# A change to a kernel

A Trainium2 kernel in raw Bass. Each change is traced through the code before it is run; then its result is given, and at the end why.

## The kernel

This version passes the check below. Parts that the changes do not touch are left out, as marked.

~~~python
import concourse.bass as bass
from concourse import mybir
from contextlib import ExitStack
F32 = mybir.dt.float32
F32R = mybir.dt.float32r
U8 = mybir.dt.uint8
ACT = mybir.ActivationFunctionType
ALU = mybir.AluOpType
AX = mybir.AxisListType
P = 128
BIG = 2.0 ** 100
LAG = 3
SPLIT_AT = 2
RECIPROCAL_PARTS = 4
FIRST_TURN = """S0 Q0 A10 S1 K0 A11 Q1 A12 S2 V0 P0 D L0 S3 A0 M0.0.0 M0.1.0 S4 K1 E0 L1 S5 K2 A1 E1 A2 E2 A3 L2 M0.0.1
                E3 K3 F L3 A4 M1.0.0 A5 S6 V1 S7 M1.1.0 O0.0 S8 M0.1.1 M0.0.3 A6 P1 M0.0.2 M0.1.2 M0.1.3 S9 S10 M1.0.2
                V2 A7 M1.1.2 O0.1 M1.0.1 S11 M1.0.3 M1.1.1 M1.1.3 N A8 O1.0 V3 S12 A9 R O1.1 H""".split()
ODD_TURN = """S0 Q0 K0 A10 S1 P0 Q1 L0 K1 S2 M0.0.0 A11 S3 A12 L1 M0.1.0 K2 D M1.0.0 S4 S5 L2 A0 K3 A1 E0 V4 E1 L3 A2
              A3 M0.0.1 S6 M0.0.2 M0.1.1 M0.0.3 M0.1.3 S7 M0.1.2 S8 M1.1.0 A4 M1.0.1 A5 V5 M1.1.1 M1.0.3 M1.0.2 S9 A6
              M1.1.2 M1.1.3 E2 E3 S10 V6 S11 A7 A8 N R F S12 A9 P1""".split()
EVEN_TURN = """S0 Q0 Q1 K0 K1 S1 K2 L0 P0 A10 L1 L2 A11 A12 S2 M0.0.0 A0 D E0 E1 V0 S3 V1 V2 M0.1.0 M0.0.1 M1.0.0 S4 K3
               A1 P1 M0.0.2 L3 S5 S6 M0.1.1 M0.1.2 A2 S7 M1.0.1 M1.0.2 M0.0.3 A3 M1.1.1 M0.1.3 S8 S9 M1.1.2 M1.1.0 A4
               A5 E2 E3 M1.0.3 V3 A6 M1.1.3 A7 S10 S11 A8 F N R A9 S12""".split()
LAST_BUT_ONE_TURN = """S0 A10 X K0 S1 A11 Q0 Q1 K1 B L0 K2 A12 L1 A0 L2 S2 S3 M0.0.0 D M0.1.0 Y A1 K3 A2 M0.0.1 L3 S4 S5 A3
                       M0.0.3 M0.0.2 S6 M0.1.3 M1.0.0 M0.1.2 S7 S8 M1.0.2 M1.1.0 A4 S9 M0.1.1 M1.0.1 M1.1.1 S10 S11 P0 M1.0.3
                       A5 M1.1.2 M1.1.3 S12 N A6 E0 P1 E1 E2 E3 A7 A8 R F A9 Z""".split()
LAST_TURN = """S0 T0 U0 T1 T2 S1 W0 W1 U1 T3 U2 A10 A11 A12 S2 U3 T4 C U4 A0 G0 I K0 K1 Q0 D Q1 S3 L0 G1 L1 V0 M0.0.0
               M0.1.0 A1 M0.0.1 E0 S4 K2 M1.0.0 L2 S5 P0 A2 E1 A3 K3 L3 G2 M0.1.1 G3 M0.0.3 M0.0.2 V1 E2 S6 M1.1.0 S7
               M0.1.3 A4 E3 S8 V2 M1.0.1 M1.1.1 A5 M0.1.2 S9 M1.0.3 V3 M1.0.2 S10 M1.1.2 M1.1.3 A6 A7 S11 V4 N F V5 P1
               R V6 A8 S12 A9""".split()
def attention_order(pairs, tiles):
    turns = {0: FIRST_TURN, pairs - 2: LAST_BUT_ONE_TURN, pairs - 1: LAST_TURN}
    order = []
    for j in range(pairs):
        ahead_before, before = (0, j - 1) if j else (-1, pairs - 1)
        ahead_next, following = (0, j + 1) if j + 1 < pairs else (1, 0)
        for word in turns.get(j, ODD_TURN if j % 2 else EVEN_TURN):
            kind, numbers = word[0], tuple(int(n) for n in word[1:].split(".") if n)
            if kind in "XYZBCITUWG":
                order.append((1, (kind,) + numbers))
# ... lines 41 to 54 left out
def cross_attention_kernel(nc, x, media, media_mask, ln_q_g, ln_q_b, Wq, Wkv, Wo, attn_gate,
                           ln_ff_g, ln_ff_b, W1, W2, ff_gate, W_mem, W_gate, b_gate, norm_w, out):
    BATCH, TOK, DIM = x.shape
    KEYS, MED = media.shape[1:]
    INNER = Wq.shape[1]
    FF = W1.shape[1]
    HD = 64
    PAIRS = INNER // (2 * HD)
    QT = TOK // P
    DT = DIM // P
    FT = FF // P
    KT = -(-KEYS // P)
    TAIL = KEYS - (KT - 1) * P
    GROUPS = -(-KT // 2)
    KPAD = KEYS + KEYS % 2
    assert QT == 2 and DT == 2 and MED == P and TOK == 256 and KT % 2 == 1
    CHUNKS = [(0, 402), (402, 802), (802, 1202), (1202, KPAD)]
    NCH = len(CHUNKS)
    PRING = 4
    LN_EPS, RMS_EPS = 1e-5, 1e-6
    Q_SCALE = HD ** -0.5
    L1_SCALE = float(DIM) ** -0.5
    MASK_ROW, ONE_ROW, KX = 64, 96, 97
    TURN = 3
    TUNITS = -(-KT // TURN)
    NG, NT = PAIRS * GROUPS, PAIRS * KT
    SBANKS, ABANKS = 2, 4
    BODY = attention_order(PAIRS, KT)
    assert (PAIRS, KT, GROUPS, NCH, TUNITS) == (8, 13, 7, 4, 5)
    FIRST = [key for key in BODY if key[0] == 1]
    LAST = [key for key in BODY if key[0] == 0]
    COUNTED = {"aux_full": "KVMRTWGC", "act_aux": "VRWG", "dve_aux": "LMUC", "k_hi": "K", "t_hi": "T", "q_hi": "Q",
               "q_lo": "P", "m4_ready": "N", "negm_ready": "N", "q_scale_ready": "B", "z_ready": "Z",
               "var_ready": "X", "rstd_ready": "Y", "mask_row_ready": "I"}
    EMPTIED_BY = {"K": "L", "T": "U"}
    def counts(name, order):
        some = [x for x in order if x[1][0] in COUNTED[name]]
        return {x: n + 1 for n, x in enumerate(some)}
    IN_FIRST, IN_BODY = ({n: counts(n, order) for n in COUNTED} for order in (FIRST, BODY))
    def count(name, ahead, item):
        per, before = len(IN_BODY[name]), len(IN_FIRST[name])
        if ahead or (0, item) in IN_BODY[name]:
            return before + IN_BODY[name][(ahead, item)], per
        return before + IN_BODY[name][(1, item)] - per, per
    def aux_bank(ahead, item):
        return (count("aux_full", ahead, item)[0] - 1) % ABANKS
    AUX_BEFORE = {}
# ... lines 102 to 104 left out
        for n, key in enumerate(some):
            if n >= ABANKS and (order is FIRST or n >= len(IN_FIRST["aux_full"])):
                AUX_BEFORE[order is FIRST, key] = some[n - ABANKS]
    assert len(IN_BODY["aux_full"]) % ABANKS == 0, len(IN_BODY["aux_full"])
    assert all(IN_BODY[n][x] - len(IN_BODY[n]) + len(IN_FIRST[n]) == k
               for n in COUNTED for x, k in IN_FIRST[n].items())
    def acc_count(n):
        if n < 0:
            return acc_count(n + NG) - NG
        j, g = divmod(n, GROUPS)
        return j * GROUPS + (1 if g <= 1 else g if g < GROUPS - 1 else GROUPS)
    x_v = x.rearrange("b (t p) d -> b p t d", p=P)
    out_v = out.rearrange("b (t p) d -> b p t d", p=P)
    media_full = media[:, 0:(KT - 1) * P, :].rearrange("b (t p) e -> b p t e", p=P)
    media_tail = media[:, (KT - 1) * P:KEYS, :]
    LANES = 2
    assert BATCH % LANES == 0
    with ExitStack() as ctx:
        phase = ExitStack()
        def sb(name, shape, dt=F32):
            return ctx.enter_context(nc.sbuf_tensor(name, shape, dt))
        def ph(name, shape, dt=F32):
            return phase.enter_context(nc.sbuf_tensor(name, shape, dt))
        def sem(name):
            return ctx.enter_context(nc.semaphore(name))
        ident = sb("ident", [P, P])
        ones = sb("ones", [P, P])
        mhalf = sb("mhalf", [P, QT])
        norms = sb("norms", [P, 4, DT])
        gates = sb("gates", [P, 2])
        xs = sb("xs", [P, BATCH, QT, DIM])
        stat = sb("stat", [P, LANES, QT, 6])
        mv = sb("mv", [P, LANES, QT, 2])
        var = sb("var", [P, LANES, QT])
        rstd = sb("rstd", [P, LANES, QT])
        nat0 = sb("nat0", [P, KT, MED])
        kk = ph("kk", [P, 2, 2, 2, KPAD], F32R)
        wk_hi, wk_lo = ph("wk_hi", [P, INNER], F32R), ph("wk_lo", [P, INNER], F32R)
        wv_hi, wv_lo = ph("wv_hi", [P, INNER], F32R), ph("wv_lo", [P, INNER], F32R)
        wo = ph("wo", [P, PAIRS, DIM])
        wq = ph("wq", [P, DT, INNER])
        normrows = ph("normrows", [4 * DT, P])
        mt_hi, mt_lo = ph("mt_hi", [MED, KPAD], F32R), ph("mt_lo", [MED, KPAD], F32R)
        mask8 = ph("mask8", [P, KEYS], U8)
        msum = ph("msum", [P, 4])
        qs = ph("qs", [P, 1])
        z = ph("z", [P, QT, DIM])
        zt = ph("zt", [P, DT, TOK])
        qf = ph("qf", [P, PAIRS, TOK])
        ot = ph("ot", [P, PAIRS, TOK])
        qh = ph("qh", [P, 2, 2 * TOK], F32R)
        qm = ph("qm", [KX, 2 * TOK], F32R)
        ql = ph("ql", [KX, 2, 2 * TOK], F32R)
        v = ph("v", [P, 2, KT, 2 * P])
        pe_ring = ph("p_ring", [P, PRING, 1024])
        stage = pe_ring[:, :, :].rearrange("p a b -> p (a b)")
        raw_kv = stage[:, 0:2 * INNER]
        acc = ph("acc", [P, 1024])
        mx = ph("mx", [P, 4, NCH])
        m4 = ph("m4", [P, 4])
        negm = ph("negm", [P, 4])
        rec = ph("rec", [P, TOK])
        phase.close()
        w1 = ph("w1", [P, DT, FF])
        raw_wg = ph("raw_wg", [P, DT, 2 * DIM])
        wm = ph("wm", [P, DT, MED])
        bgate = ph("bgate", [1, DIM])
        wg = ph("wg", [P, 2 * DT, DIM])
        wmt = ph("wmt", [MED, DIM])
        w2 = ph("w2", [P, FT, DIM])
        normw = ph("normw", [P, DIM])
        nat1 = ph("nat1", [P, KT, MED])
        nats = [nat0, nat1]
        def lanes(name, shape, dt=F32):
            return [ph(f"{name}{lane}", shape, dt) for lane in range(LANES)]
        mts_hi, mts_lo = lanes("t_mt_hi", [MED, KPAD], F32R), lanes("t_mt_lo", [MED, KPAD], F32R)
        zs = lanes("t_z", [P, QT, DIM])
        zts = lanes("t_zt", [P, DT, TOK])
        gts = lanes("t_gelu", [P, FT, TOK])
        x2s = lanes("t_x2", [P, QT, DIM])
        gms_hi, gms_lo = lanes("t_gm_hi", [MED, TOK], F32R), lanes("t_gm_lo", [MED, TOK], F32R)
        p1s = lanes("t_p1", [P, QT, KPAD])
        pts = lanes("t_pt", [P, KT, TOK])
        uts = lanes("t_u", [MED, TOK])
        cxs = lanes("t_cx", [P, QT, DIM])
        cts = lanes("t_ct", [P, DT, TOK])
        gate_s = lanes("t_gate", [P, QT, DIM])
        fuseds = lanes("t_fused", [P, QT, DIM])
        squares = lanes("t_square", [P, QT, DIM])
        ress = lanes("t_res", [P, QT, DIM])
        l1top = lanes("t_top", [P, 2])
        l1max = lanes("t_max", [P, QT])
        l1den = lanes("t_den", [P, QT])
        l1rec = lanes("t_rec", [P, QT])
        l1sum = lanes("t_sum", [P, QT])
        ctx.enter_context(phase)
        psum = ctx.enter_context(nc.psum_tensor("psum", [P, 4096], F32))
        score_bank, aux, o_bank = ([psum[:, 512 * i:512 * (i + 1)] for i in some]
                                   for some in (range(0, SBANKS), range(SBANKS, 6), range(6, 8)))
        wide = psum[:, 0:2048]
        side = [psum[:, 512 * i:512 * (i + 1)] for i in (4, 5)]
        lane_psum = [psum[:, 2048 * lane:2048 * (lane + 1)] for lane in range(LANES)]
        lane_bank = [[lane_psum[lane][:, 512 * i:512 * (i + 1)] for i in range(4)] for lane in range(LANES)]
        NAMES = """norms_in norms_psum norms_ready kv_in wq_in weights_in consts identity slot1_rows kv_hi kv_split gates_ready
            gate_weights_in wmt_psum wmt_ready late_weights_in
            x0_in x_in media_in mask_in mask_rows0 mask_rows1 mask_row_ready q_scale_ready var_ready rstd_ready z_ready
            t_hi q_hi q_lo aux_full act_aux dve_aux k_hi m4_ready negm_ready s_full p_ready av_done acc_done
            den_full rec_ready norm_done attn_proj x1_ready dve_step tail_step""".split()
        LANE_NAMES = """media_in media_t_psum media_hi media_lo pad_ready var_ready rstd_ready z_ready zt_psum zt_ready
            ff1_psum gelu_ready ff2_psum x2_ready x2t_psum x2t_ready gm_psum gm_hi_ready gm_lo_ready l1_scores
            l1_max l1_exp pt_psum pt_act pt_dve u_psum u_ready ctx_psum ctx_ready ct_psum ct_ready gate_psum
            gate_ready fused_ready square_ready ssq_ready rms_ready out_ready out_stored""".split()
        S = {n: sem("s_" + n) for n in NAMES}
        S.update({(n, lane): sem(f"s_{n}_{lane}") for n in LANE_NAMES for lane in range(LANES)})
        DVE_STEPS = 5
        TAIL_STEPS = 7 * LANES
        START = {"mask_rows0": 16, "mask_rows1": 16, "den_full": 1, "norm_done": 2, "x1_ready": 1, "s_full": 1,
                 "p_ready": SBANKS, "av_done": PRING, "acc_done": PRING + 1}
        START.update({(n, lane): by for n, by in (("u_psum", 1), ("gate_ready", 1), ("out_stored", 16))
                      for lane in range(LANES)})
        def need(eng, name, b, per, k):
            eng.wait_ge(S[name], b * per + (k + START.get(name, 0)))
        def need_item(eng, name, b, ahead, item, back=0):
            value, per = count(name, ahead, item)
            twice = 2 if name == "k_hi" else 1
            need(eng, name, b, twice * per, twice * value - back)
        def emptied(eng, b, ahead, item):
            kind = EMPTIED_BY.get(item[0], item[0])
            need_item(eng, "dve_aux" if kind in COUNTED["dve_aux"] else "act_aux", b, ahead, (kind,) + item[1:])
        def split_mm(dst, parts):
            for n, (a, m) in enumerate(parts):
                mm = nc.tensor.matmul(dst, a, m, start=(n == 0), stop=(n == len(parts) - 1))
            return mm
        def rows_of(t):
            return P if t < KT - 1 else TAIL
        def turned(u):
            return u * TURN * P, min((u + 1) * TURN * P, KEYS)
        block = ctx.enter_context(nc.Block())
        @block.sync
        def _(sp):
            for name, value in START.items():
                sp.sem_inc(S[name], value)
            sp.dma_start(xs[:, 0, :, :], x_v[0, :, :, :]).then_inc(S["x0_in"], 16)
            sp.dma_start(nat0[:, 0:KT - 1, :], media_full[0, :, :, :]).then_inc(S["media_in"], 16)
# ... lines 249 to 254 left out
            sp.dma_start(wq[:, :, :], Wq.rearrange("(t p) n -> p t n", p=P)).then_inc(S["wq_in"], 16)
            for dst, src in (
                (wo[:, :, :], Wo.rearrange("(t p) n -> p t n", p=P)),
                (gates[:, 0:1], attn_gate.rearrange("(a n) -> a n", a=1).broadcast_to([P, 1])),
                (gates[:, 1:2], ff_gate.rearrange("(a n) -> a n", a=1).broadcast_to([P, 1])),
            ):
                sp.dma_start(dst, src).then_inc(S["weights_in"], 16)
            for i in range(1, BATCH):
                sp.dma_start(xs[:, i, :, :], x_v[i, :, :, :]).then_inc(S["x_in"], 16)
            def copy_mask_row(slot, h):
                sp.dma_start(kk[MASK_ROW:MASK_ROW + 1, 1, slot, h, 0:KEYS].bitcast(F32),
                             kk[MASK_ROW:MASK_ROW + 1, 1, 0, 0, 0:KEYS].bitcast(F32))\
                    .then_inc(S[f"mask_rows{slot}"], 16)
# ... lines 268 to 284 left out
            need(sp, "s_full", BATCH, NT, 0)
            for dst, src in (
                (raw_wg[:, :, :], W_gate.rearrange("(t p) n -> p t n", p=P)),
                (wm[:, :, :], W_mem.rearrange("(t p) n -> p t n", p=P)),
                (bgate[:, :], b_gate.rearrange("(a n) -> a n", a=1)),
            ):
                sp.dma_start(dst, src).then_inc(S["gate_weights_in"], 16)
            for dst, src in (
                (w1[:, :, :], W1.rearrange("(t p) n -> p t n", p=P)),
                (w2[:, :, :], W2.rearrange("(t p) n -> p t n", p=P)),
                (normw[:, :], norm_w.rearrange("(a n) -> a n", a=1).broadcast_to([P, DIM])),
            ):
                sp.dma_start(dst, src).then_inc(S["late_weights_in"], 16)
            with sp.Fori(0, BATCH // LANES) as it:
                for lane in range(LANES):
# ... lines 300 to 310 left out
        def _(pool):
            nc.gpsimd.memset(ident[:, :], 0.0).then_inc(S["identity"], 1)
            pool.wait_ge(S["identity"], 1)
            nc.gpsimd.affine_select(out=ident[:, :], in_=ident[:, :], compare_op=ALU.not_equal, fill=1.0,
                                    base=0, pattern=[[-1, P]], channel_multiplier=1).then_inc(S["identity"], 1)
            nc.gpsimd.memset(mhalf[:, :], -0.5).then_inc(S["identity"], 1)
            pool.wait_ge(S["identity"], 3)
            nc.gpsimd.memset(kk[ONE_ROW:ONE_ROW + 1, 1, 0, :, :].bitcast(F32), 1.0).then_inc(S["identity"], 1)
            def reciprocal_root(lane, done):
                nc.gpsimd.tensor_tensor(rstd[:, lane, :], var[:, lane, :], mhalf[:, :], ALU.pow).then_inc(S[done], 1)
            def sums(b, next_batch):
                for j in range(PAIRS):
                    n0 = j * GROUPS
                    need(pool, "p_ready", b, NT, j * KT + 4)
                    need(pool, "den_full", b, PAIRS, j)
                    nc.gpsimd.tensor_tensor(acc[:, :], pe_ring[:, n0 % PRING, :], pe_ring[:, (n0 + 1) % PRING, :],
                                            ALU.add).then_inc(S["acc_done"], 1)
                    if next_batch and j == PAIRS - 2:
                        need(pool, "var_ready", b, 1, 2)
                        reciprocal_root(0, "rstd_ready")
                    for g in range(2, GROUPS - 1):
                        need(pool, "p_ready", b, NT, j * KT + 2 * g + 2)
                        need(pool, "acc_done", b, NG, n0 + g - 1)
                        nc.gpsimd.tensor_tensor(acc[:, :], acc[:, :], pe_ring[:, (n0 + g) % PRING, :],
                                                ALU.add).then_inc(S["acc_done"], 1)
                    need(pool, "acc_done", b, NG, n0 + GROUPS - 2)
                    nc.gpsimd.tensor_tensor(acc[:, 0:512], acc[:, 0:512], acc[:, 512:1024],
                                            ALU.add).then_inc(S["acc_done"], 1)
                    need(pool, "p_ready", b, NT, (j + 1) * KT)
                    need(pool, "acc_done", b, NG, n0 + GROUPS - 1)
                    nc.gpsimd.tensor_tensor(acc[0:TAIL, 0:512], acc[0:TAIL, 0:512],
                                            pe_ring[0:TAIL, (n0 + GROUPS - 1) % PRING, 0:512],
                                            ALU.add).then_inc(S["acc_done"], 1)
            pool.wait_ge(S["identity"], 4)
            pool.wait_ge(S["var_ready"], 1)
            reciprocal_root(0, "rstd_ready")
            pool.wait_ge(S["rstd_ready"], 1)
            nc.gpsimd.memset(kk[HD:ONE_ROW, 1, 1, :, :].bitcast(F32), 0.0).then_inc(S["slot1_rows"], 1)
            pool.wait_ge(S["slot1_rows"], 1)
            nc.gpsimd.memset(kk[MASK_ROW:MASK_ROW + 1, 1, 1, :, KEYS:KPAD].bitcast(F32), -BIG)\
                .then_inc(S["slot1_rows"], 1)
            nc.gpsimd.memset(kk[ONE_ROW:ONE_ROW + 1, 1, 1, :, :].bitcast(F32), 1.0).then_inc(S["slot1_rows"], 1)
            pool.wait_ge(S["slot1_rows"], 3)
            with pool.Fori(0, BATCH - 1) as b:
                sums(b, True)
            sums(BATCH - 1, False)
            with pool.Fori(0, BATCH // LANES) as it:
                for lane in range(LANES):
                    need(pool, ("var_ready", lane), it, 1, 1)
                    reciprocal_root(lane, ("rstd_ready", lane))
                for lane in range(LANES):
                    need(pool, ("ssq_ready", lane), it, 1, 1)
                    reciprocal_root(lane, ("rms_ready", lane))
        @block.scalar
        def _(act):
            def attention(b, order):
                for ahead, item in order:
# ... lines 368 to 377 left out
                    if kind in COUNTED["aux_full"] and kind not in "MC":
                        need_item(act, "aux_full", b, ahead, item)
                        bank = aux[aux_bank(ahead, item)]
                    if kind == "T":
                        c0, c1 = turned(j)
                        nc.scalar.copy(mt_hi[:, c0:c1], bank[:, 0:c1 - c0]).then_inc(S["t_hi"], 1)
                    elif kind == "W":
                        nc.scalar.activation(zt[:, j, :], bank[:, 0:TOK], ACT.Identity,
                                             scale=norms[:, 0, j:j + 1], bias=norms[:, 1, j:j + 1])\
                            .then_inc(S["act_aux"], 1)
                    elif kind == "G":
                        if j == 0:
                            need_item(act, "dve_aux", b, ahead, ("C",))
                        if order is not FIRST:
                            need_item(act, "q_lo", b, 0, ("P", 2 * j + 1, 1))
                        nc.scalar.activation(qf[:, 2 * j:2 * j + 2, :], bank.rearrange("p (a q) -> p a q", a=2),
                                             ACT.Copy, scale=qs[:, 0:1]).then_inc(S["act_aux"], 1)
                    elif kind == "K":
# ... lines 396 to 399 left out
                        for h in range(2):
                            src = bank[h * HD:(h + 1) * HD, 0:c1 - c0]
                            nc.scalar.copy(kk[0:HD, :, j % 2, h, c0:c1],
                                           src.unsqueeze(1).broadcast_to([HD, 2, c1 - c0])).then_inc(S["k_hi"], 1)
                    elif kind == "V":
                        u = item[2]
# ... lines 406 to 409 left out
                        nc.scalar.copy(v[0:n, j % 2, 2 * u:2 * u + w, :],
                                       bank[0:n, 0:w * 256].rearrange("p (t n) -> p t n", t=w))\
                            .then_inc(S["act_aux"], 1)
                    elif kind == "R":
                        nc.scalar.copy(ql[ONE_ROW:ONE_ROW + 1, j % 2, :], bank[ONE_ROW:ONE_ROW + 1, :])\
                            .then_inc(S["act_aux"], 1)
                    elif kind == "S":
# ... lines 417 to 433 left out
            nc.scalar.copy(wmt[:, :], side[0][:, 0:DIM]).then_inc(S["wmt_ready"], 1)
            need(act, "x1_ready", BATCH, 1, 0)
            with act.Fori(0, BATCH // LANES) as it:
                for lane in range(LANES):
# ... lines 438 to 460 left out
                    nc.scalar.activation(gms_hi[lane][:, :], lane_bank[lane][3][:, 0:TOK], ACT.Copy, scale=L1_SCALE)\
                        .then_inc(S["gm_hi_ready", lane], 1)
                for t in range(QT):
                    for lane in range(LANES):
                        need(act, ("l1_max", lane), it, QT, t + 1)
                        nc.scalar.activation(p1s[lane][:, t, 0:KEYS], lane_psum[lane][:, 0:KEYS], ACT.Exp,
                                             bias=l1max[lane][:, t:t + 1],
                                             accum_out=l1den[lane][:, t:t + 1]).then_inc(S["l1_exp", lane], 1)
                for lane in range(LANES):
                    for u in range(0, GROUPS, 2):
                        need(act, ("pt_psum", lane), it, GROUPS, u + 1)
                        r = rows_of(2 * u)
                        w = 2 if 2 * u + 1 < KT else 1
                        nc.scalar.copy(pts[lane][0:r, 2 * u:2 * u + w, :],
                                       lane_bank[lane][u % 4][0:r, 0:w * TOK].rearrange("p (t q) -> p t q", t=w))\
                            .then_inc(S["pt_act", lane], 1)
                for lane in range(LANES):
                    need(act, ("u_psum", lane), it, 1, 1)
                    nc.scalar.copy(uts[lane][:, :], lane_bank[lane][3][:, 0:TOK]).then_inc(S["u_ready", lane], 1)
                for lane in range(LANES):
                    need(act, ("ct_psum", lane), it, 1, 1)
                    nc.scalar.copy(cts[lane][:, :, :], lane_bank[lane][2].rearrange("p (t q) -> p t q", t=DT))\
                        .then_inc(S["ct_ready", lane], 1)
                for lane in range(LANES):
                    need(act, ("gate_psum", lane), it, 1, 1)
                    nc.scalar.activation(gate_s[lane][:, :, :], lane_bank[lane][3].rearrange("p (t d) -> p t d", t=QT),
                                         ACT.Tanh, scale=0.5).then_inc(S["gate_ready", lane], 1)
                for lane in range(LANES):
                    need(act, ("fused_ready", lane), it, 1, 1)
                    for t in range(QT):
                        last = nc.scalar.activation(squares[lane][:, t, :], fuseds[lane][:, t, :], ACT.Square,
                                                    accum_out=l1sum[lane][:, t:t + 1])
                    last.then_inc(S["square_ready", lane], 1)
        @block.vector
        def _(dve):
            steps = [0]
            nc.vector.memset(ones[:, :], 1.0)
            nc.vector.memset(kk[HD:ONE_ROW, 1, 0, :, :].bitcast(F32), 0.0)
            nc.vector.memset(qm[HD:KX, :].bitcast(F32), 0.0)
            nc.vector.memset(ql[HD:KX, :, :].bitcast(F32), 0.0)
            nc.vector.memset(mt_hi[:, KEYS:KPAD].bitcast(F32), 0.0)
            nc.vector.memset(mt_lo[:, KEYS:KPAD].bitcast(F32), 0.0).then_inc(S["dve_step"], 1)
            dve.wait_ge(S["dve_step"], 1)
            nc.vector.memset(kk[MASK_ROW:MASK_ROW + 1, 1, 0, :, KEYS:KPAD].bitcast(F32), -BIG)
            nc.vector.memset(qm[MASK_ROW:MASK_ROW + 1, :].bitcast(F32), 1.0)
            nc.vector.memset(ql[MASK_ROW:MASK_ROW + 1, :, :].bitcast(F32), 1.0).then_inc(S["consts"], 1)
            dve.wait_ge(S["x0_in"], 16)
            def attention(b, order):
                steps[0] = 0
                def step(instruction):
                    steps[0] += 1
                    instruction.then_inc(S["dve_step"], 1)
                    dve.wait_ge(S["dve_step"], b * DVE_STEPS + (DVE_STEPS + steps[0] + 1))
                for ahead, item in order:
                    kind, j = item[0], None if len(item) == 1 else item[1]
                    if order is FIRST and item == ("T", SPLIT_AT):
                        for i, (lo, hi) in enumerate(((wk_lo, wk_hi), (wv_lo, wv_hi))):
                            dve.wait_ge(S["kv_hi"], i + 1)
                            nc.vector.tensor_tensor(lo[:, :], raw_kv[:, i * INNER:(i + 1) * INNER],
                                                    hi[:, :].bitcast(F32), ALU.subtract).then_inc(S["kv_split"], 1)
                    if kind == "X":
                        for t in range(QT):
                            last = nc.vector.bn_stats(stat[:, 0, t, :], xs[:, b + 1, t, :])
                        step(last)
                        nc.vector.memset(var[:, 0, :], 0.0)
                        for t in range(QT):
                            last = nc.vector.bn_aggr(mv[:, 0, t, :], stat[:, 0, t, :])
                        step(last)
                        nc.vector.tensor_scalar(var[:, 0, :], mv[:, 0, :, 1], LN_EPS, None, ALU.add)\
                            .then_inc(S["var_ready"], 1)
                    elif kind == "Z":
                        need(dve, "rstd_ready", b, 1, 2)
                        for t in range(QT):
# ... lines 534 to 562 left out
                    elif kind == "Q":
                        h, s = item[2], j % 2
                        if h == 0:
# ... lines 566 to 568 left out
                            if order is not FIRST or j:
                                before = (ahead, j - 1) if j else (0, PAIRS - 1)
                                need_item(dve, "dve_aux", b, before[0], ("M", before[1], 1, 1, NCH - 1))
                        src = qf[h * HD:(h + 1) * HD, j, :]
                        cols = slice(h * TOK, (h + 1) * TOK)
                        nc.vector.tensor_copy(qh[0:HD, s, cols], src)
                        nc.vector.tensor_copy(qh[HD:P, s, cols], src)
                        nc.vector.tensor_copy(qm[0:HD, cols], src).then_inc(S["q_hi"], 1)
                    elif kind == "P":
                        h, s = item[2], j % 2
                        need_item(dve, "q_hi", b, ahead, ("Q", j, h))
                        part = slice(h * HD, (h + 1) * HD)
                        cols = slice(h * TOK, (h + 1) * TOK)
                        nc.vector.tensor_tensor(ql[0:HD, s, cols], qf[part, j, :], qh[part, s, cols].bitcast(F32),
                                                ALU.subtract).then_inc(S["q_lo"], 1)
                    elif kind == "L":
                        c0, c1 = CHUNKS[item[2]]
                        keys = ("K",) + item[1:]
                        bank, s = aux[aux_bank(ahead, keys)], j % 2
                        for h in range(2):
                            need_item(dve, "k_hi", b, ahead, keys, 1 - h)
                            last = nc.vector.tensor_tensor(kk[HD:P, 0, s, h, c0:c1], bank[h * HD:(h + 1) * HD, 0:c1 - c0],
                                                           kk[0:HD, 0, s, h, c0:c1].bitcast(F32), ALU.subtract)
                        last.then_inc(S["dve_aux"], 1)
# ... lines 593 to 603 left out
                    elif kind == "E":
                        i, w = item[2], TOK // RECIPROCAL_PARTS
                        if i == 0:
                            need(dve, "norm_done", b, PAIRS, j)
                            need(dve, "den_full", b, PAIRS, j + 1)
                        nc.vector.reciprocal(rec[:, i * w:(i + 1) * w], o_bank[j % 2][:, TOK + i * w:TOK + (i + 1) * w])\
                            .then_inc(S["rec_ready"], 1)
                    elif kind == "F":
                        need(dve, "rec_ready", b, PAIRS * RECIPROCAL_PARTS, (j + 1) * RECIPROCAL_PARTS)
                        nc.vector.tensor_tensor(ot[:, j, :], o_bank[j % 2][:, 0:TOK], rec[:, :], ALU.mult)\
                            .then_inc(S["norm_done"], 1)
                    elif kind == "H":
                        need(dve, "attn_proj", b, 1, 1)
                        for t in range(QT):
                            last = nc.vector.scalar_tensor_tensor(
                                xs[:, b, t, :], o_bank[1][:, t * DIM:(t + 1) * DIM], gates[:, 0:1],
                                xs[:, b, t, :], ALU.mult, ALU.add)
                        last.then_inc(S["x1_ready"], 1)
                assert steps[0] in (0, DVE_STEPS), steps[0]
            attention(-1, FIRST)
# ... lines 624 to 627 left out
            attention(BATCH - 1, LAST)
            need(dve, "x1_ready", BATCH, 1, 0)
            for lane in range(LANES):
                nc.vector.memset(mts_hi[lane][:, KEYS:KPAD].bitcast(F32), 0.0)
                nc.vector.memset(mts_lo[lane][:, KEYS:KPAD].bitcast(F32), 0.0).then_inc(S["pad_ready", lane], 1)
            with dve.Fori(0, BATCH // LANES) as it:
                steps[0] = 0
                def step(instruction):
                    steps[0] += 1
                    instruction.then_inc(S["tail_step"], 1)
                    dve.wait_ge(S["tail_step"], it * TAIL_STEPS + steps[0])
                for lane in range(LANES):
                    for t in range(QT):
# ... lines 641 to 682 left out
                    for u in range(1, GROUPS, 2):
                        need(dve, ("pt_psum", lane), it, GROUPS, u + 1)
                        nc.vector.tensor_copy(pts[lane][:, 2 * u:2 * u + 2, :],
                                              lane_bank[lane][u % 4].rearrange("p (t q) -> p t q", t=2))\
                            .then_inc(S["pt_dve", lane], 1)
                for lane in range(LANES):
                    need(dve, ("l1_exp", lane), it, QT, QT)
                    step(nc.vector.reciprocal(l1rec[lane][:, :], l1den[lane][:, :]))
                    need(dve, ("ctx_psum", lane), it, 1, 1)
                    for t in range(QT):
                        last = nc.vector.tensor_scalar(cxs[lane][:, t, :], lane_bank[lane][1][:, t * DIM:(t + 1) * DIM],
                                                       l1rec[lane][:, t:t + 1], None, ALU.mult)
                    last.then_inc(S["ctx_ready", lane], 1)
                for lane in range(LANES):
                    gate, fused = gate_s[lane][:, :, :], fuseds[lane][:, :, :]
                    need(dve, ("gate_ready", lane), it, 1, 1)
                    step(nc.vector.tensor_scalar(gate, gate, 0.5, 0.5, ALU.mult, ALU.add))
                    step(nc.vector.tensor_tensor(fused, gate, cxs[lane][:, :, :], ALU.mult))
                    nc.vector.tensor_tensor(fused, fused, x2s[lane][:, :, :], ALU.add).then_inc(S["fused_ready", lane], 1)
                for lane in range(LANES):
                    need(dve, ("square_ready", lane), it, 1, 1)
                    nc.vector.tensor_scalar(var[:, lane, :], l1sum[lane][:, :], 1.0 / DIM, RMS_EPS, ALU.mult, ALU.add)\
                        .then_inc(S["ssq_ready", lane], 1)
                for lane in range(LANES):
                    need(dve, ("rms_ready", lane), it, 1, 1)
                    if lane == 0:
                        dve.wait_ge(S["late_weights_in"], 16 * 3)
                    need(dve, ("out_stored", lane), it, 16, 0)
                    for t in range(QT):
                        nc.vector.scalar_tensor_tensor(ress[lane][:, t, :], fuseds[lane][:, t, :],
                                                       rstd[:, lane, t:t + 1], normw[:, :],
                                                       ALU.mult, ALU.mult).then_inc(S["out_ready", lane], 1)
            assert steps[0] == TAIL_STEPS, steps[0]
        @block.tensor
        def _(pe):
            mm = nc.tensor.matmul
            pe.wait_ge(S["identity"], 3)
            def transpose_tokens(dst, src):
                for t in range(DT):
                    for q in range(QT):
                        last = nc.tensor.transpose(dst[:, t * TOK + q * P:t * TOK + (q + 1) * P],
                                                   src[:, q, t * P:(t + 1) * P], ident[:, :])
                return last
            def attention(b, order):
                for ahead, item in order:
                    kind, j = item[0], None if len(item) == 1 else item[1]
                    if order is FIRST and item == ("K", 0, 0):
                        pe.wait_ge(S["kv_split"], 2)
                    if order is FIRST and item == ("W", 0):
                        pe.wait_ge(S["norms_in"], 16 * 4)
                        nc.tensor.transpose(o_bank[1][:, 0:4 * DT], normrows[:, :], ident[0:4 * DT, 0:4 * DT])\
                            .then_inc(S["norms_psum"], 1)
                    if order is FIRST and item == ("G", 0):
                        pe.wait_ge(S["wq_in"], 16)
                    if kind in COUNTED["aux_full"]:
                        bank = aux[aux_bank(ahead, item)]
                        if (order is FIRST, (ahead, item)) in AUX_BEFORE:
                            emptied(pe, b, *AUX_BEFORE[order is FIRST, (ahead, item)])
                    if kind == "T":
                        if j == 0:
                            need(pe, "media_in", b, 32, 64)
                        for i, t in enumerate(range(TURN * j, min(TURN * (j + 1), KT))):
                            r = rows_of(t)
                            last = nc.tensor.transpose(bank[:, i * P:i * P + r], nat0[0:r, t, :], ident[0:r, 0:r])
                        last.then_inc(S["aux_full"], 1)
                    elif kind == "W":
                        need(pe, "z_ready", b, 1, 2)
                        for q in range(QT):
                            last = nc.tensor.transpose(bank[:, q * P:(q + 1) * P], z[:, q, j * P:(j + 1) * P], ident[:, :])
                        last.then_inc(S["aux_full"], 1)
                    elif kind == "C":
                        need(pe, "q_scale_ready", b, 1, 2)
                        mm(bank[:, 0:1], ones[MASK_ROW:MASK_ROW + 1, :], msum[MASK_ROW:MASK_ROW + 1, 2:3],
                           start=True, stop=True).then_inc(S["aux_full"], 1)
                    elif kind == "G":
                        need_item(pe, "act_aux", b, ahead, ("W", DT - 1))
                        for i in range(2):
                            c0 = (2 * j + i) * P
                            for t in range(DT):
                                last = mm(bank[:, i * TOK:(i + 1) * TOK], wq[:, t, c0:c0 + P], zt[:, t, :],
                                          start=(t == 0), stop=(t == DT - 1))
                        last.then_inc(S["aux_full"], 1)
                    elif kind == "K":
# ... lines 766 to 768 left out
                        w = slice(j * P, (j + 1) * P)
                        split_mm(bank[:, 0:c1 - c0], [(wk_hi[:, w], mt_hi[:, c0:c1]), (wk_hi[:, w], mt_lo[:, c0:c1]),
                                                      (wk_lo[:, w], mt_hi[:, c0:c1])]).then_inc(S["aux_full"], 1)
                    elif kind == "V":
                        w = slice(j * 256, (j + 1) * 256)
                        for i, t in enumerate(range(2 * item[2], min(2 * item[2] + 2, KT))):
                            r = rows_of(t)
                            k = slice(t * P, t * P + r)
                            last = split_mm(bank[0:r, i * 256:(i + 1) * 256],
                                            [(mt_hi[:, k], wv_hi[:, w]), (mt_hi[:, k], wv_lo[:, w]),
                                             (mt_lo[:, k], wv_hi[:, w])])
                        last.then_inc(S["aux_full"], 1)
                    elif kind == "M":
# ... lines 782 to 789 left out
                        q0 = h * TOK + t * P
                        mm(bank[:, 0:c1 - c0], qm[:, q0:q0 + P], kk[0:KX, 1, j % 2, h, c0:c1],
                           start=True, stop=True).then_inc(S["aux_full"], 1)
                    elif kind == "R":
                        need_item(pe, "negm_ready", b, ahead, ("N", j))
                        for i in range(4):
                            last = mm(bank[ONE_ROW:ONE_ROW + 1, i * P:(i + 1) * P], negm[:, i:i + 1], ident[:, :],
                                      start=True, stop=True)
                        last.then_inc(S["aux_full"], 1)
                    elif kind == "S":
# ... lines 800 to 808 left out
                        for h in range(2):
                            q = slice(h * TOK, (h + 1) * TOK)
                            dst = score_bank[m % SBANKS][0:r, q]
                            mm(dst, kk[:, 0, s, h, k], qh[:, s, q], start=True, stop=False)
                            last = mm(dst, kk[0:KX, 1, s, h, k], ql[:, s, q], start=False, stop=True)
                        last.then_inc(S["s_full"], 1)
                    elif kind == "A":
# ... lines 816 to 820 left out
                        if t == 0:
                            if j == 1:
                                need(pe, "x1_ready", b, 1, ahead)
                            else:
                                need(pe, "norm_done", b, PAIRS, jj - 1)
                            need_item(pe, "act_aux", b, ahead, ("V", j // 2, GROUPS - 1))
                        r = rows_of(t)
                        for h in range(2):
                            d0 = (j % 2) * P + h * HD
                            last = mm(o_bank[s][h * HD:(h + 1) * HD, 0:TOK], v[0:r, (j // 2) % 2, t, d0:d0 + HD],
                                      pe_ring[0:r, n % PRING, i * 512 + h * TOK:i * 512 + (h + 1) * TOK],
                                      start=(t == 0), stop=(t == KT - 1))
                        if i == 1 or t == KT - 1:
                            last.then_inc(S["av_done"], 1)
                    elif kind == "D":
# ... lines 836 to 845 left out
                        for h in range(2):
                            last = mm(o_bank[j % 2][h * HD:(h + 1) * HD, TOK:2 * TOK], ones[:, 0:HD],
                                      acc[:, h * TOK:(h + 1) * TOK], start=True, stop=True)
                        last.then_inc(S["den_full"], 1)
                    elif kind == "O":
                        t, part = item[1:]
                        if t == 0 and part == 0:
                            need(pe, "norm_done", b, PAIRS, PAIRS)
                        for i in range(part * PAIRS // 2, (part + 1) * PAIRS // 2):
                            last = mm(o_bank[1][:, t * DIM:(t + 1) * DIM], ot[:, i, t * P:(t + 1) * P], wo[:, i, :],
                                      start=(i == 0), stop=(i == PAIRS - 1))
                        if t == QT - 1 and part == 1:
                            last.then_inc(S["attn_proj"], 1)
            attention(-1, FIRST)
            pe.wait_ge(S["weights_in"], 16 * 3)
# ... lines 861 to 863 left out
            pe.wait_ge(S["wmt_ready"], 1)
            need(pe, "x1_ready", BATCH, 1, 0)
            with pe.Fori(0, BATCH // LANES) as it:
                for lane in range(LANES):
# ... lines 868 to 880 left out
                for lane in range(LANES):
                    need(pe, ("zt_ready", lane), it, 1, 1)
                    for f in range(FT):
                        if f == FT // 2:
                            need(pe, ("media_lo", lane), it, 2, 2)
                        for t in range(DT):
                            last = mm(lane_psum[lane][:, f * TOK:(f + 1) * TOK], w1[:, t, f * P:(f + 1) * P],
                                      zts[lane][:, t, :], start=(t == 0), stop=(t == DT - 1))
                        if f % 4 == 3:
                            last.then_inc(S["ff1_psum", lane], 1)
                for lane in range(LANES):
                    for t in range(QT):
                        for f in range(FT):
                            if t == 0 and f % 4 == 0:
                                need(pe, ("gelu_ready", lane), it, 2, f // 4 + 1)
                            last = mm(lane_bank[lane][t][:, 0:DIM], gts[lane][:, f, t * P:(t + 1) * P],
                                      w2[:, f, :], start=(f == 0), stop=(f == FT - 1))
                        last.then_inc(S["ff2_psum", lane], 1)
# ... lines 899 to 901 left out
                for lane in range(LANES):
                    need(pe, ("x2t_ready", lane), it, 1, 1)
                    for t in range(DT):
                        last = mm(lane_bank[lane][3][:, 0:TOK], wm[:, t, :], zts[lane][:, t, :],
                                  start=(t == 0), stop=(t == DT - 1))
                    last.then_inc(S["gm_psum", lane], 1)
# ... lines 908 to 935 left out
                for lane in range(LANES):
                    need(pe, ("pt_act", lane), it, GROUPS // 2 + 1, GROUPS // 2 + 1)
                    need(pe, ("pt_dve", lane), it, GROUPS // 2, GROUPS // 2)
                    for t in range(KT):
                        r = rows_of(t)
                        last = mm(lane_bank[lane][3][:, 0:TOK], nats[lane][0:r, t, :], pts[lane][0:r, t, :],
                                  start=(t == 0), stop=(t == KT - 1))
                    last.then_inc(S["u_psum", lane], 1)
                for lane in range(LANES):
                    need(pe, ("u_ready", lane), it, 1, 1)
                    for q in range(QT):
                        last = mm(lane_bank[lane][1][:, q * DIM:(q + 1) * DIM], uts[lane][:, q * P:(q + 1) * P],
                                  wmt[:, :], start=True, stop=True)
                    last.then_inc(S["ctx_psum", lane], 1)
                for lane in range(LANES):
                    need(pe, ("ctx_ready", lane), it, 1, 1)
                    transpose_tokens(lane_bank[lane][2], cxs[lane]).then_inc(S["ct_psum", lane], 1)
                for lane in range(LANES):
                    need(pe, ("ct_ready", lane), it, 1, 1)
                    for q in range(QT):
                        dst = lane_bank[lane][3][:, q * DIM:(q + 1) * DIM]
                        for t in range(DT):
                            mm(dst, zts[lane][:, t, q * P:(q + 1) * P], wg[:, t, :], start=(t == 0), stop=False)
                        for t in range(DT):
                            mm(dst, cts[lane][:, t, q * P:(q + 1) * P], wg[:, DT + t, :], start=False, stop=False)
                        last = mm(dst, ones[0:1, :], bgate[:, :], start=False, stop=True)
                    last.then_inc(S["gate_psum", lane], 1)
_INS = ['x', 'ctx_1024', 'mask_BxS2_bk0', 'L0_xattn_ln_q_g', 'L0_xattn_ln_q_b', 'L0_xattn_Wq', 'L0_xattn_Wkv',
        'L0_xattn_Wo', 'L0_xattn_attn_gate', 'L0_xattn_ln_ff_g', 'L0_xattn_ln_ff_b', 'L0_xattn_W1', 'L0_xattn_W2',
        'L0_xattn_ff_gate', 'L1_xattn_W_mem', 'L1_xattn_W_gate', 'L1_xattn_b_gate', 'L1_xattn_norm_w']
def kernel(**inputs):
# ... lines 967 to 972 left out
    for name in _INS:
        a = _np.ascontiguousarray(inputs[name])
        arrays[f"in_{name}_dram"] = a
        args.append(nc.dram_tensor(f"in_{name}_dram", a.shape, _mybir.dt.from_np(a.dtype), kind="ExternalInput").ap())
    shape = inputs['x'].shape
    args.append(nc.dram_tensor("out_0_dram", shape, _mybir.dt.float32, kind="ExternalOutput").ap())
# ... lines 979 to 982 left out
~~~

## The check

Each version is built for the chip and then run in the instruction-level simulator with its race detector on. The run must end, and the outputs must be finite and agree with the reference within bounds. A version can fail by a data race, a semaphore race, a deadlock, NaN or inf, wrong values, a read of memory that it has not written, or a refusal by the build. The simulator fills memory that was never written with NaN and refuses most reads of bytes that still belong to an earlier tile. The race detector takes semaphore waits and drains, with what follows from them, as order. Queue order serves between TensorE's matmuls and transposes, except in the row-tile case below; on another engine it does not order a compute instruction's write after an earlier compute instruction's read, whatever the distance. It also counts as data races, when nothing orders them, two engines on one PSUM bank and 32-partition quadrant, reads included; two matmuls from different row tiles of one tiling mode into one bank and quadrant; and two Pool instructions in which different Q7 cores both read or both write the same 16 partitions, the cores being counted from each operand's start partition. A wait on an engine's compute instruction covers its earlier compute instructions. Most reads of SBUF or PSUM bytes last written under another tensor's name are refused, padding included.

## Change 1, to the kernel above

~~~diff
--- before.py
+++ after.py
@@ -138,6 +138,7 @@
         var = sb("var", [P, LANES, QT])
         rstd = sb("rstd", [P, LANES, QT])
         nat0 = sb("nat0", [P, KT, MED])
+        warm = sb("warm", [P, 512], F32R)
         kk = ph("kk", [P, 2, 2, 2, KPAD], F32R)
         wk_hi, wk_lo = ph("wk_hi", [P, INNER], F32R), ph("wk_lo", [P, INNER], F32R)
         wv_hi, wv_lo = ph("wv_hi", [P, INNER], F32R), ph("wv_lo", [P, INNER], F32R)
@@ -209,7 +210,7 @@
             gate_weights_in wmt_psum wmt_ready late_weights_in
             x0_in x_in media_in mask_in mask_rows0 mask_rows1 mask_row_ready q_scale_ready var_ready rstd_ready z_ready
             t_hi q_hi q_lo aux_full act_aux dve_aux k_hi m4_ready negm_ready s_full p_ready av_done acc_done
-            den_full rec_ready norm_done attn_proj x1_ready dve_step tail_step""".split()
+            den_full rec_ready norm_done attn_proj x1_ready dve_step tail_step warm_ready""".split()
         LANE_NAMES = """media_in media_t_psum media_hi media_lo pad_ready var_ready rstd_ready z_ready zt_psum zt_ready
             ff1_psum gelu_ready ff2_psum x2_ready x2t_psum x2t_ready gm_psum gm_hi_ready gm_lo_ready l1_scores
             l1_max l1_exp pt_psum pt_act pt_dve u_psum u_ready ctx_psum ctx_ready ct_psum ct_ready gate_psum
@@ -494,6 +495,7 @@
         @block.vector
         def _(dve):
             steps = [0]
+            nc.vector.memset(warm[:, :].bitcast(F32), 0.75).then_inc(S["warm_ready"], 1)
             nc.vector.memset(ones[:, :], 1.0)
             nc.vector.memset(kk[HD:ONE_ROW, 1, 0, :, :].bitcast(F32), 0.0)
             nc.vector.memset(qm[HD:KX, :].bitcast(F32), 0.0)
@@ -716,6 +718,32 @@
         @block.tensor
         def _(pe):
             mm = nc.tensor.matmul
+            pe.wait_ge(S["warm_ready"], 1)
+            warm32 = warm[:, :].bitcast(F32)
+            spare = [psum[:, 512 * i:512 * (i + 1)] for i in (0, 1, 6, 7)]
+            def heat(src, bank, r0, rows, n, cols=P):
+                mm(spare[bank][0:cols, 0:n], src[r0:r0 + rows, 0:cols], src[r0:r0 + rows, 0:n], start=True, stop=True)
+            for i in range(14):
+                heat(warm, i % 2, 0, P, 512)
+            for i in range(8):
+                heat(warm, i % 2, 0, P, 256)
+            for i in range(12):
+                heat(warm, i % 2, 64 * (i % 2), 64, 256)
+            for i in range(6):
+                heat(warm, 0, 0, 64, 256)
+            for i in range(8):
+                heat(warm, i % 2, 64 * (i % 2), 64, 512)
+            for i in range(6):
+                heat(warm32, i % 2, 64 * (i % 2), 64, 256)
+            for i in range(3):
+                heat(warm32, 0, 0, 64, 256)
+            for i in range(8):
+                heat(warm, i % 4, 32 * (i % 4), 32, 256)
+            for i in range(8):
+                heat(warm, i % 2, 0, P, 128)
+            for i in range(4):
+                heat(warm, i % 2, 64 * (i % 2), 64, 256)
+                heat(warm, 2 + i % 2, 0, P, 256)
             pe.wait_ge(S["identity"], 3)
             def transpose_tokens(dst, src):
                 for t in range(DT):
~~~

### Trace

1. The diff, hunk by hunk.
- Hunk 1 adds the persistent SBUF tensor `warm`, [128, 512] float32r, 2048 bytes a partition, ahead of the `ph` tensors.
- Hunk 2 adds the semaphore `warm_ready`.
- Hunk 3 puts a VectorE memset of `warm` (viewed as F32, value 0.75) first on that queue; it increments `warm_ready` by 1.
- Hunk 4 makes TensorE wait for `warm_ready` >= 1 and issue ten loops of `heat` matmuls into `spare` = PSUM banks 0, 1, 6, 7, all `start=True, stop=True`, with 128, 64 or 32 contraction rows, before `pe.wait_ge(S["identity"], 3)`.

2. Space. The shapes of the second phase are partly known: QT = 2 and DT = 2 give TOK = DIM = 256, MED = 128. `TAIL_STEPS` aside, `ff1_psum` with `f % 4 == 3` and a per-trip count of 2 for `gelu_ready` gives FT = 8. KT = 13 gives KPAD near 1600. Per lane: mts 2 x 6.4 KB, p1s 12.8 KB, pts 13.3 KB, gts 8.2 KB, nine tiles of 2 KB (zs, zts, x2s, cxs, cts, gate, fused, squares, res), three of 1 KB: about 68.6 KB, 137 KB for two lanes. Weights: w1 8, raw_wg 4, wm 1, bgate 1, wg 4, wmt 1, w2 8, normw 1, nat1 6.5 KiB: about 35 KB. Persistent: nat0 6.5 KiB, about 1.3 KiB small, xs 2 KiB x BATCH. BATCH is not printed, so that phase's total cannot be formed; with 8 batches it is near 197 KB of about 212 KB usable, and there 2 KiB more fits.

3. Semaphores. The count rises by one: 48 plain names plus 2 x 39 lane names, well under 256. `warm_ready` has one increment and one wait at 1, and is not in `START`, so no other increment can meet the wait.

4. Who writes `warm` before the first read? `nc.vector.memset(warm[:, :].bitcast(F32), 0.75).then_inc(S["warm_ready"], 1)` covers all 128 partitions x 512 columns under the name `warm`, and `pe.wait_ge(S["warm_ready"], 1)` precedes every `heat`. The widest read is `src[0:128, 0:512]`, inside the tensor. The VectorE neighbour, `memset(ones...)`, touches another tensor. The largest product sum is 128 x 0.5625 = 72, finite.

5. Operand legality. Outputs are `spare[bank][0:128, 0:n]` with n <= 512, one bank each, fp32. Both operands share the start partition r0 in {0, 32, 64, 96}, the values the Trainium skill, "TensorE: Matmul & The Clock Gate", lists for the row tile position. Column counts are even. Whether float32r operands with 32 or 64 rows at an offset are accepted, the Trainium skill does not say; a refusal stays possible and is unsupported by any printed line.

6. Row tiles and banks, loop by loop. With `cols=P` every output spans partitions 0 to 127, so all four quadrants of the bank. The check counts two matmuls from different row tiles of one tiling mode into one bank and quadrant as a race, and no semaphore wait stands between any two `heat` calls.
- Loops 1, 2, 9: 128 rows, r0 = 0, banks 0 and 1 in turn; a single row tile, ordered by the queue.
- Loop 3: i = 0 gives bank 0, r0 0; i = 1 gives bank 1, r0 64; i = 11 gives bank 1, r0 64.
- Loops 4 and 7: bank 0, r0 0, 64 rows.
- Loops 5 and 6: the pairing of loop 3.
- Loop 8: 32 rows; i = 0..3 gives (bank 0, r0 0), (bank 1, r0 32), (bank 6, r0 64), (bank 7, r0 96); i = 4..7 repeats it.
- Loop 10: 64-row tiles as in loop 3, between 128-row matmuls into banks 6 and 7.
In the 64-row mode bank 0 only sees r0 0 and bank 1 only r0 64. In the 32-row mode each bank sees one tile. Inside the warm-up the rule is kept; bank 1 gets r0 64 (64-row mode) and r0 32 (32-row mode), which are different modes.

7. Do the later matmuls of `attention(-1, FIRST)` clash with a warm-up tile of the same mode? The first into a warm-up bank is `nc.tensor.transpose(o_bank[1][:, 0:4 * DT], normrows[:, :], ident[0:4 * DT, 0:4 * DT])`. `o_bank` is banks 6 and 7, so `o_bank[1]` is bank 7, which is `spare[3]`. `normrows` is [8, 128]: 8 rows from partition 0, which falls in the smallest tile, 32 rows, at row position 0. Its output covers 128 partitions, columns 0 to 7. Loop 8 at i = 3 and i = 7 wrote bank 7, columns 0 to 255, from the 32-row tile at r0 96. The Trainium skill, "PSUM — Partial Sum Buffer", states that different row tiles may not reach one bank together and that software has to synchronise them; its warning is that the collision goes by bank and quadrant, not address.

8. Is that pair ordered? The `heat` matmuls carry no `then_inc`. With no drain printed between the two, an order here needs a TensorE increment issued after loop 8 and a chain of waits back to TensorE before item ("W", 0). In `LAST_TURN` the words flagged ahead come as T0 U0 T1 T2 W0. The transposes T0, T1, T2 increment `aux_full`, but their banks are aux 0, 1, 2 and W0 takes aux 3; `AUX_BEFORE` begins at `n >= ABANKS`, n = 4, so no `emptied` wait comes before W0. The printed TensorE waits after the warm-up and up to that transpose are `identity` >= 3, `media_in` and `norms_in` >= 64. The first follows Pool's startup instructions; the others are DMA completions. The `norms_in` DMAs are not printed, and `FIRST` may hold further items through lines 41 to 54, also left out. On the printed lines nothing derived from a TensorE completion is waited on. Between the two writes lie the 128-row matmuls of loop 10 into bank 7 (i = 1, 3), which give queue order only, and the check excludes that across row tiles. The pair stands unordered.

9. Remaining places. Score matmuls into banks 0 and 1 use 128 and KX = 97 rows, the full-row mode, and come after `emptied` waits that cover the warm-up. The A tail with r = TAIL rows and the D and O matmuls into banks 6 and 7 come after many such waits. ScalarE and VectorE reach banks 0, 1, 6, 7 only behind TensorE increments (such as `norms_psum`, `s_full`, `den_full`), which cover earlier matmuls. Written-bits: A starts with `start=(t == 0)`, S, D and O with `start=True` on their first matmul, so the leftover sums are overwritten.

10. Weighing. Initialisation, semaphore and values close cleanly. A refusal over space or over float32r row tiles would come first but has no printed support. The finding with support is step 8: the 32-row tile at row 96 and the 8-row `normrows` transpose at row 0 both write bank 7 with no wait between them, on every schedule. It would fall away if the detector looks only at the latest writer of the bank, the 128-row matmul of loop 10. The forecast is a reported PSUM data race.

Verdict before the run: it fails with a data race (chance of passing: 42 in 100).

### Result

The version failed with a data race.

~~~text
PsumBankConflict: PSUM bank conflict (core 0): PE WRITE(psum) and the earlier PE WRITE(psum) both use PSUM bank 7, partitions 0-31, and nothing orders them: the earlier instruction is PE instruction #65 and engine PE is only synchronized with PE instructions through #0. PSUM collision: two Tensor Engine matmuls from different row tiles (stationary operands at SBUF partitions 96 and 0, tiling mode 32x128) write the same PSUM bank quadrant (partitions 0-127 and 0-127) without ordering. The PE array runs different row tiles of one tiling mode concurrently; on trn2 this is NRT error 1004 (PSUM_COLLISION) at 4 or more fp32 columns per matmul and silently wrong sums at 1-2 columns.
Prior Instruction I-4534 :  PE Matmult out=[dt.float32@psum_set+3584:[[4096, 128], [1, 256]]] in=[dt.float32r@warm_set+49152:[[512, 32], [1, 256]], dt.float32r@warm_set+49152:[[512, 32], [1, 128]]] start_tensor_calc=True stop_tensor_calc=True tile_size=(32, 128) tile_position=(96, 0) 
Current Instruction I-4563 :  PE Matmult wait:S[s_norms_in]>=64 out=[dt.float32@psum_set+3584:[[4096, 128], [1, 8]]] in=[dt.float32@ident_set:[[128, 8], [1, 8]], dt.float32@normrows_set:[[128, 8], [1, 128]]] start_tensor_calc=True stop_tensor_calc=True is_transpose=True tile_size=(32, 128) tile_position=(0, 0)  update:S[s_norms_psum]++1
~~~

## Trying a fix

Steps 7 and 8 hold. Instruction #65 is the `i = 7` call of loop 8 (rows 96 to 127 into bank 7); the current one is the `normrows` transpose at row 0, and PE is synchronized only through #0. Bank 7 must see row tile 0 in 32-row mode.

~~~diff
--- before.py
+++ after.py
@@ -739,5 +739,5 @@
                 heat(warm32, 0, 0, 64, 256)
             for i in range(8):
-                heat(warm, i % 4, 32 * (i % 4), 32, 256)
+                heat(warm, 3 - i % 4, 32 * (i % 4), 32, 256)
             for i in range(8):
                 heat(warm, i % 2, 0, P, 128)
~~~

Reversing the banks gives `spare[3]`, bank 7, row 0, the tile of the `normrows` transpose, so queue order serves. Banks 6, 1 and 0 get rows 32, 64 and 96, one tile each in this mode; all eight matmuls and four row tiles stay. Bank 0 now sees row 0 in 64-row mode and row 96 in 32-row mode, different modes, as bank 1 did before. No count or space changes. The main risk is a hidden fault in left-out lines. Chance of passing: 90 in 100.

The patched version passed the check.

The run confirms the forecast; the patched version was not run on a chip. The patch cures the fault: bank 7 now sees one row tile in 32-row mode, so queue order serves. It adds no wait and gives up no `heat` matmul and no row tile. "Bank 7 must see row tile 0" is too strong: a semaphore wait between the two writes, or keeping bank 7 out of loop 8, would also remove the pair. The printed lines show no second place to mend.

## Why change 1 failed

The rule: different row tiles of one tiling mode need a semaphore wait or a drain between their writes to one bank and quadrant. The check states it, and so does the Trainium skill, "PSUM — Partial Sum Buffer". In the kernel before the change the `normrows` transpose was the first printed write to its bank, so it had no such partner.

On a chip a true overlap raises error 1004 by that page, but 16 more `heat` matmuls stand between the pair and the skill describes matmuls as completing in program order, so harm is unclear (not run).

The trace in hindsight. Steps 7 and 8 decided it, and they hold.

Step 2 rested on a guess of 8 batches. Step 7 inferred the 32-row mode for an 8-row transpose; `tile_size=(32, 128)` confirms it. Step 8 rested on left-out lines for `FIRST` and the `norms_in` DMAs; "synchronized with PE instructions through #0" confirms that no wait covered the warm-up.

The version built and ran, which settles the doubts over space and float32r row tiles in steps 2 and 5; the patched version keeps both and passed. The doubt of step 10 is settled too: the detector looked past the later 128-row writes to bank 7.

To carry over. When matmuls with fewer than 128 rows are added with no increment behind them, list bank, tiling mode and row tile for each, and compare the entries with one another, with earlier small matmuls and transposes into those banks that no wait or drain orders before them, and with later ones, up to the first drain or the first TensorE wait that follows from the completion of a matmul or transpose issued after them. An 8-row transpose counted here as a 32-row tile at row 0.
